# Graph network edge scores, segment softmax and neighbour aggregation over a graph

A Trainium2 kernel in raw Bass, and a series of changes to it. Each change is traced through the code, then its result is given.

The kernel runs a graph network in phases, each with its own semaphores, buffers and one block per engine. In `score_pass` the edges come in 104 batches of eight tiles: Pool gathers source rows, SP loads destination windows, the vector engine builds one-hot tiles in `hot`, PE transposes them into `pT`, the scalar engine copies them to `hotT`, and PE multiplies them with the windows into `pK`, which `meet` combines with the gathered rows. `hot`, `hotT`, `rows`, `winr` and `pK` have two halves, while `pT` has one copy. Counting semaphores order the engines: `s_hot`, `s_tr`, `s_hotT` and `s_dst` follow a batch through its stages, and `s_used` gives a half of `pK` back. Layer 1 also runs an MLP on each edge and accumulates node degrees in `pD`.

## The inputs

The reference program's inputs, by name, type and shape:

~~~text
x: float32 [6250, 128]
src: int32 [106250]
dst: int32 [106250]
edge_weight: float32 [106250]
L0_gnn_Wq: float32 [128, 128]
L0_gnn_bq: float32 [128]
L0_gnn_Wk: float32 [128, 128]
L0_gnn_bk: float32 [128]
L0_gnn_Wv: float32 [128, 128]
L0_gnn_bv: float32 [128]
L0_gnn_Ws: float32 [128, 128]
L0_gnn_bs: float32 [128]
L0_gnn_Wg: float32 [384, 1]
L0_gnn_bg: float32 [1]
L0_gnn_gamma: float32 [128]
L0_gnn_beta: float32 [128]
L0_gnn_alpha: float32 []
L1_gnn_mlp_w1: float32 [256, 64]
L1_gnn_mlp_b1: float32 [64]
L1_gnn_mlp_w2: float32 [64, 1]
L1_gnn_mlp_b2: float32 [1]
L1_gnn_conv_w: float32 [128, 128]
L1_gnn_conv_b: float32 [128]
L2_gnn_W1: float32 [128, 128]
L2_gnn_b1: float32 [128]
L2_gnn_W2: float32 [128, 128]
L2_gnn_b2: float32 [128]
L3_gnn_W: float32 [4, 128, 32]
L3_gnn_a_l: float32 [4, 32, 1]
L3_gnn_a_r: float32 [4, 32, 1]
L3_gnn_bias: float32 [128]
~~~

## The kernel

This version passes the check below. Parts that the changes do not touch are left out, as marked.

~~~python
import concourse.bass as bass
from concourse import mybir
from contextlib import ExitStack
fp32 = mybir.dt.float32
i32 = mybir.dt.int32
ALU = mybir.AluOpType
ACT = mybir.ActivationFunctionType
AX = mybir.AxisListType.X
P = 128
N = 6250
E = 106250
F = 128
H = 4
D = F // H
NB = -(-N // P)
NTAIL = N - (NB - 1) * P
NPAD = NB * P
TB = 8
T = -(-E // (P * 32)) * 32
EP = T * P
BATCHES = T // TB
ROUNDS = BATCHES // 2
ROWS = NPAD + P
GB = 7
GROUPS = NB // GB
CH = 32
CT = T // CH
CE = CT * P
BIG = 1e30
SCALE = 1.0 / float(D) ** 0.5
assert NB % GB == 0 and T % CH == 0 and BATCHES % 2 == 0
class Chain:
    def __init__(self, eng, sem, start=0):
        self.eng, self.sem, self.start, self.n = eng, sem, start, 0
    def link(self, ins):
        self.n += 1
        ins.then_inc(self.sem, 1)
        self.eng.wait_ge(self.sem, self.start + self.n)
class Phase(ExitStack):
    def __init__(self, nc):
        super().__init__()
        self.nc, self.sems = nc, []
    def __exit__(self, *exc):
        if self.sems and exc[0] is None:
            self.nc.clear_and_free_semaphores(self.sems)
            self.nc.all_engine_barrier()
        return super().__exit__(*exc)
def gnn_kernel(nc, a, out):
    ctx = ExitStack()
    def sb(name, shape, dt=fp32, where=None):
        return (where or ctx).enter_context(nc.sbuf_tensor(name, shape, dt))
    def ps(where, name, shape):
        return where.enter_context(nc.psum_tensor(name, shape, fp32))
    def sem(where, name):
        s = nc.alloc_semaphore(name)
        where.sems.append(s)
        return s
    def dram(name, shape):
        return nc.dram_tensor(name, shape, fp32, kind="Internal").ap()
# ... lines 60 to 67 left out
    with ctx:
# ... lines 69 to 89 left out
        def of_batch(n):
            return score[:].rearrange("p (h t) -> p t h", h=H)[:, bass.ds(n * TB, TB), :]
        def bcast(v, n):
            return bass.AP(tensor=v.tensor, offset=v.offset, ap=[[0, P], [1, n]])
        with Phase(nc) as cx:
# ... lines 95 to 106 left out
            s_wa = sem(cx, "s_wa")
            pW = ps(cx, "pW", [P, 2, F])
            with nc.Block() as block:
                @block.sync
# ... lines 111 to 140 left out
                        for h in range(H):
                            sp.dma_start(att[h * D:(h + 1) * D, k * H + h:k * H + h + 1], a[name][h]).then_inc(s_att, 16)
                    tabs = (tab_qv, tab_k, tab_a, tab_b, tab_row, tab_wh, tab_er)
                    for t in tabs:
                        sp.dma_start(t[NPAD:ROWS, :], zero[:, 0:t.shape[1]]).then_inc(s_pad, 16)
                    sp.wait_ge(s_ld, 16 * len(loads))
                    sp.wait_ge(s_att, 16 * 2 * H)
                    sp.wait_ge(s_pad, 16 * len(tabs))
                    sp.wait_ge(s_in, 16 * 5)
                @block.gpsimd
                def _(pool):
                    nc.gpsimd.iota(iota[:], [[1, P]], base=0, channel_multiplier=0,
                                   allow_small_or_imprecise_dtypes=True).then_inc(s_io, 1)
                    nc.gpsimd.memset(ident[:], 0.0).then_inc(s_io, 1)
                    pool.wait_ge(s_io, 2)
                    nc.gpsimd.affine_select(out=ident[:], in_=ident[:], compare_op=ALU.not_equal, fill=1.0,
                                            base=0, pattern=[[-1, P]], channel_multiplier=1).then_inc(s_io, 1)
                @block.vector
                def _(dve):
                    nc.vector.memset(x_nat[:, NB - 1, :], 0.0)
                    nc.vector.memset(att[:], 0.0)
                    nc.vector.memset(b_gate[:], 0.0)
                    nc.vector.memset(zero[:], 0.0).then_inc(s_zero, 1)
                    nc.vector.memset(local[:], 0.0)
                    nc.vector.memset(base[:], 0)
                    nc.vector.memset(ones[:], 1.0).then_inc(s_set, 1)
                    dve.wait_ge(s_in, 16 * 5)
                    dve.wait_ge(s_set, 1)
                    nc.vector.tensor_tensor(local[:, 0:T], dst_pt[:], base_all[:], ALU.subtract)
                    nc.vector.tensor_copy(base[0:1, 0:T], dst_pt[0:1, :])
                    dve.wait_ge(s_ld, 16 * 29)
                    nc.vector.tensor_tensor(wgs[:, 0, :], wg[:, 0, :], wg[:, 2, :], ALU.add)
                    nc.vector.tensor_tensor(wgs[:, 1, :], wg[:, 1, :], wg[:, 2, :], ALU.subtract)
                    dve.wait_ge(s_gatT, 1)
                    nc.vector.tensor_copy(gatT[:], pW[:, 0, :]).then_inc(s_gatc, 1)
                    dve.wait_ge(s_wa, 1)
                    nc.vector.tensor_copy(w_of["gat"][:, F:F + 2 * H], pW[:, 1, 0:2 * H])
                @block.tensor
                def _(pe):
                    pe.wait_ge(s_ld, 16 * 29)
                    pe.wait_ge(s_io, 3)
                    nc.tensor.transpose(pW[:, 0, :], w_of["gat"][:, 0:F], ident[:]).then_inc(s_gatT, 1)
                    pe.wait_ge(s_gatc, 1)
                    pe.wait_ge(s_att, 16 * 2 * H)
                    nc.tensor.matmul(pW[:, 1, 0:2 * H], gatT[:], att[:], start=True, stop=True).then_inc(s_wa, 1)
        def onehot(dst, n):
            return nc.vector.tensor_tensor(dst, iota[:].unsqueeze(1).to_broadcast([P, TB, P]),
                                           local[:, bass.ds(n * TB, TB)].unsqueeze(2).to_broadcast([P, TB, P]),
                                           ALU.is_equal)
        def score_pass(layer):
            table, win = {0: (tab_qv, tab_k), 1: (tab_a, tab_b), 3: (tab_wh, tab_er)}[layer]
            RW, WW = table.shape[1], win.shape[1]
            spills = layer != 1
            v0 = F if layer == 0 else 0
            with Phase(nc) as cx:
                L = f"l{layer}_"
                idx = sb(L + "idx", [P, 2 * TB], i32, cx)
                rows = sb(L + "rows", [P, 2 * TB, RW], fp32, cx)
                hot = sb(L + "hot", [P, 2, TB, P], fp32, cx)
                hotT = sb(L + "hotT", [P, 2, TB, P], fp32, cx)
                winr = sb(L + "winr", [P, 2 * TB, WW], fp32, cx)
                pT = ps(cx, L + "pT", [P, TB, P])
                pK = ps(cx, L + "pK", [P, 2, TB, WW])
                s_rows = [sem(cx, L + f"s_rows{b}") for b in range(2)]
                s_win = [sem(cx, L + f"s_win{b}") for b in range(2)]
                s_spill = [sem(cx, L + f"s_spill{b}") for b in range(2)]
                s_idx = sem(cx, L + "s_idx")
                s_used = sem(cx, L + "s_used")
                s_hot = sem(cx, L + "s_hot")
                s_tr = sem(cx, L + "s_tr")
                s_hotT = sem(cx, L + "s_hotT")
                s_dst = sem(cx, L + "s_dst")
                s_chain = sem(cx, L + "s_chain")
                s_ew = sem(cx, L + "s_ew")
                if layer == 1:
                    pre = sb(L + "pre", [P, 2, TB, WW], fp32, cx)
                    act = sb(L + "act", [P, 2, TB, WW], fp32, cx)
                    logit = sb(L + "logit", [P, 2, TB], fp32, cx)
                    lo = sb(L + "lo", [P, 2, TB, P], fp32, cx)
                    hi = sb(L + "hi", [P, 2, TB, 2 * NB], fp32, cx)
                    dst_i = sb(L + "dst_i", [P, T], i32, cx)
                    dst_d = sb(L + "dst_d", [P, T], i32, cx)
                    dlo, dhi = acc[:, 0, 0:T], acc[:, 1, 0:T]
                    zer = sb(L + "zer", [P, P], fp32, cx)
                    pD = ps(cx, L + "pD", [P, 2 * NB])
                    s_dl = sem(cx, L + "s_dl")
                    s_pre = s_used
                    s_act = sem(cx, L + "s_act")
                    s_logit = sem(cx, L + "s_logit")
                    s_edge = sem(cx, L + "s_edge")
                    s_hi = sem(cx, L + "s_hi")
                    s_count = sem(cx, L + "s_count")
                    s_deg = sem(cx, L + "s_deg")
                    s_dend = sem(cx, L + "s_dend")
                    s_sqrt = sem(cx, L + "s_sqrt")
                    s_zer = sem(cx, L + "s_zer")
                if layer == 0:
                    prod = sb(L + "prod", [P, 2, TB, F], fp32, cx)
                if layer == 3:
                    lin = sb(L + "lin", [P, 2, TB, H], fp32, cx)
                    lnw = sb(L + "lnw", [P, T], fp32, cx)
                    s_lin = sem(cx, L + "s_lin")
                    s_lnc = sem(cx, L + "s_lnc")
                    s_lnw = sem(cx, L + "s_lnw")
                with nc.Block() as block:
                    @block.sync
                    def _(sp):
                        if layer == 1:
                            sp.dma_start(dst_i[:], a["dst_pt"]).then_inc(s_dl, 16)
                            sp.sem_inc(s_deg, 2)
                        if layer == 3:
                            sp.dma_start(lnw[:], a["ew_pt"]).then_inc(s_ew, 16)
                        sp.sem_inc(s_dst, 2)
                        for b in range(2):
                            sp.sem_inc(s_spill[b], 16)
                        regs = [sp.alloc_register(L + f"win{u}") for u in range(TB)]
                        def load_windows(n, b):
                            sp.load(regs, base[0:1, bass.ds(n * TB, TB)])
                            sp.wait_ge(s_dst, n + 1)
                            for u in range(TB):
                                at = sp.snap(regs[u], min_val=0, max_val=N)
                                sp.dma_start(winr[:, b * TB + u, :], win[bass.ds(at, P), :]).then_inc(s_win[b], 16)
                        def store_values(n, b, i):
                            sp.wait_ge(s_rows[b], i * (16 * TB) + 16 * TB)
                            sp.dma_start(spill[:, bass.ds(n * TB, TB), :], rows[:, b * TB:(b + 1) * TB, v0:v0 + F]
                                         ).then_inc(s_spill[b], 16)
                        load_windows(0, 0)
                        with sp.Fori(0, ROUNDS) as i:
                            for b in range(2):
                                load_windows(i * 2 + b + 1, 1 - b)
                                if spills:
                                    store_values(i * 2 + b, b, i)
                        if spills:
                            for b in range(2):
                                sp.wait_ge(s_spill[b], 16 * (ROUNDS + 1))
                        sp.wait_ge(s_win[0], 16 * TB * (ROUNDS + 1))
                    @block.gpsimd
                    def _(pool):
                        pool.sem_inc(s_used, 2)
                        with pool.Fori(0, ROUNDS) as i:
                            for b in range(2):
                                pool.wait_ge(s_used, i * 2 + b + 1)
                                if spills:
                                    pool.wait_ge(s_spill[b], i * 16 + 16)
                                nc.gpsimd.tensor_copy(idx[:, b * TB:(b + 1) * TB],
                                                      src_idx[:, bass.ds((i * 2 + b) * TB, TB)]).then_inc(s_idx, 1)
                                pool.wait_ge(s_idx, 1)
                                pool.wait_ge(s_idx, i * 2 + b + 1)
                                for u in range(b * TB, (b + 1) * TB):
                                    nc.gpsimd.indirect_dma_start(
                                        rows[:, u, :], None, table,
                                        bass.IndirectOffsetOnAxis(idx[:, u:u + 1], 0)).then_inc(s_rows[b], 16)
                    @block.tensor
                    def _(pe):
                        def turn(n, b):
                            pe.wait_ge(s_hot, n + 1)
                            for u in range(TB):
                                last = nc.tensor.transpose(pT[:, u, :], hot[:, b, u, :], ident[:])
                            last.then_inc(s_tr, 1)
                        if layer == 1:
                            pe.wait_ge(s_zer, 1)
                            nc.tensor.matmul(pD[:], zer[:], zer[:, 0:2 * NB], start=True, stop=False)
                        def spread(n, b, i):
                            pe.wait_ge(s_win[b], i * (16 * TB) + 16 * TB)
                            pe.wait_ge(s_used, n + 1)
                            for u in range(TB):
                                last = nc.tensor.matmul(pK[:, b, u, :], hotT[:, b, u, :], winr[:, b * TB + u, :],
                                                        start=True, stop=True)
                            last.then_inc(s_dst, 1)
                        def degrees(n, b):
                            pe.wait_ge(s_hi, n + 1)
                            for u in range(TB):
                                last = nc.tensor.matmul(pD[:], lo[:, b, u, :], hi[:, b, u, :], start=False, stop=False)
                            last.then_inc(s_deg, 1)
                        def step(n, b, i):
                            pe.wait_ge(s_hotT, n + 1)
                            turn(n + 1, 1 - b)
                            spread(n, b, i)
                        turn(0, 0)
                        step(0, 0, 0)
                        with pe.Fori(0, ROUNDS - 1) as i:
                            step(i * 2 + 1, 1, i)
                            if layer == 1:
                                degrees(i * 2, 0)
                            step(i * 2 + 2, 0, i + 1)
                            if layer == 1:
                                degrees(i * 2 + 1, 1)
                        step(BATCHES - 1, 1, ROUNDS - 1)
                        if layer == 1:
                            degrees(BATCHES - 2, 0)
                            degrees(BATCHES - 1, 1)
                            nc.tensor.matmul(pD[:], zer[:], zer[:, 0:2 * NB], start=False, stop=True
                                             ).then_inc(s_dend, 1)
                    @block.scalar
                    def _(act_e):
                        def copy_turned(n, b):
                            act_e.wait_ge(s_tr, n + 1)
                            act_e.wait_ge(s_dst, n + 1)
                            nc.scalar.activation(hotT[:, b, 0:4, :], pT[:, 0:4, :], ACT.Copy)
                            nc.scalar.activation(hotT[:, b, 4:8, :], pT[:, 4:8, :], ACT.Copy).then_inc(s_hotT, 1)
                        if layer == 3:
                            act_e.wait_ge(s_lnc, 1)
                            nc.scalar.activation(lnw[:], lnw[:], ACT.Ln).then_inc(s_lnw, 1)
                        copy_turned(0, 0)
                        with act_e.Fori(0, ROUNDS) as i:
                            for b in range(2):
                                n = i * 2 + b
                                copy_turned(n + 1, 1 - b)
                                if layer == 1:
                                    act_e.wait_ge(s_pre, n + 3)
                                    nc.scalar.activation(act[:, b], pre[:, b], ACT.Gelu).then_inc(s_act, 1)
                                    act_e.wait_ge(s_logit, n + 1)
                                    nc.scalar.activation(score[:, bass.ds(n * TB, TB)], logit[:, b], ACT.Sigmoid,
                                                         bias=col[:, 0:1]).then_inc(s_edge, 1)
                        if layer == 1:
                            act_e.wait_ge(s_dend, 2)
                            nc.scalar.activation(dinv[:], dinv[:], ACT.Sqrt).then_inc(s_sqrt, 1)
                    @block.vector
                    def _(dve):
                        if layer == 1:
                            nc.vector.memset(zer[:], 0.0).then_inc(s_zer, 1)
                            dve.wait_ge(s_dl, 16)
                            pc = Chain(dve, s_ew)
                            pc.link(nc.vector.tensor_scalar(dst_d[:], dst_i[:], P - 1, None, ALU.bitwise_and))
                            pc.link(nc.vector.tensor_copy(dlo, dst_d[:]))
                            pc.link(nc.vector.tensor_scalar(dst_d[:], dst_i[:], 7, None, ALU.logical_shift_right))
                            pc.link(nc.vector.tensor_copy(dhi, dst_d[:]))
                        if layer == 3:
                            dve.wait_ge(s_ew, 16)
                            nc.vector.tensor_scalar(lnw[:], lnw[:], 1e-8, None, ALU.max).then_inc(s_lnc, 1)
                            dve.wait_ge(s_lnw, 1)
                        onehot(hot[:, 0], 0).then_inc(s_hot, 1)
                        def meet(n, b, i):
                            rb = rows[:, b * TB:(b + 1) * TB, :]
                            dve.wait_ge(s_dst, n + 2)
                            onehot(hot[:, 1 - b], n + 1).then_inc(s_hot, 1)
                            dve.wait_ge(s_dst, n + 3)
                            dve.wait_ge(s_rows[b], i * (16 * TB) + 16 * TB)
                            if layer == 0:
                                for g in range(2):
                                    nc.vector.tensor_tensor(prod[:, b, 4 * g:4 * g + 4, :], rb[:, 4 * g:4 * g + 4, 0:F],
                                                            pK[:, b, 4 * g:4 * g + 4, :], ALU.mult).then_inc(s_chain, 1)
                                dve.wait_ge(s_chain, 2)
                                dve.wait_ge(s_chain, n * 2 + 2)
                                nc.vector.tensor_reduce(
                                    of_batch(n), prod[:, b].rearrange("p t (h d) -> p t h d", d=D), AX, ALU.add
                                ).then_inc(s_used, 1)
                            if layer == 1:
                                nc.vector.tensor_tensor(pre[:, b], rb, pK[:, b], ALU.add).then_inc(s_pre, 1)
                            if layer == 3:
                                nc.vector.tensor_tensor(lin[:, b], rb[:, :, F:F + H], pK[:, b], ALU.add
                                                        ).then_inc(s_chain, 1)
                                dve.wait_ge(s_chain, n * 2 + 1)
                                nc.vector.scalar_tensor_tensor(lin[:, b], lin[:, b], 0.2, lin[:, b],
                                                               ALU.mult, ALU.max).then_inc(s_chain, 1)
                                dve.wait_ge(s_chain, n * 2 + 2)
                                nc.vector.tensor_tensor(
                                    of_batch(n), lin[:, b],
                                    lnw[:, bass.ds(n * TB, TB)].unsqueeze(2).to_broadcast([P, TB, H]), ALU.add
                                ).then_inc(s_used, 1)
                        def mlp_out(n, b):
                            dve.wait_ge(s_act, n + 1)
                            nc.vector.tensor_tensor(act[:, b], act[:, b],
                                                    row_of["mlp"][:, 0:WW].unsqueeze(1).to_broadcast([P, TB, WW]), ALU.mult
                                                    ).then_inc(s_chain, 1)
                            dve.wait_ge(s_chain, n + 1)
                            nc.vector.tensor_reduce(logit[:, b], act[:, b], AX, ALU.add).then_inc(s_logit, 1)
                        def degree_operands(n, b):
                            dve.wait_ge(s_deg, n + 1)
                            nc.vector.tensor_tensor(
                                lo[:, b], iota[:].unsqueeze(1).to_broadcast([P, TB, P]),
                                dlo[:, bass.ds(n * TB, TB)].unsqueeze(2).to_broadcast([P, TB, P]), ALU.is_equal)
                            nc.vector.tensor_tensor(
                                hi[:, b, :, NB:2 * NB], iota[:, 0:NB].unsqueeze(1).to_broadcast([P, TB, NB]),
                                dhi[:, bass.ds(n * TB, TB)].unsqueeze(2).to_broadcast([P, TB, NB]),
                                ALU.is_equal).then_inc(s_count, 1)
                            dve.wait_ge(s_edge, n + 1)
                            dve.wait_ge(s_count, n + 1)
                            nc.vector.tensor_tensor(
                                hi[:, b, :, 0:NB], hi[:, b, :, NB:2 * NB],
                                score[:, bass.ds(n * TB, TB)].unsqueeze(2).to_broadcast([P, TB, NB]),
                                ALU.mult).then_inc(s_hi, 1)
                        if layer == 1:
                            meet(0, 0, 0)
                            mlp_out(0, 0)
                            with dve.Fori(0, ROUNDS - 1) as i:
                                meet(i * 2 + 1, 1, i)
                                degree_operands(i * 2, 0)
                                mlp_out(i * 2 + 1, 1)
                                meet(i * 2 + 2, 0, i + 1)
                                degree_operands(i * 2 + 1, 1)
                                mlp_out(i * 2 + 2, 0)
                            meet(BATCHES - 1, 1, ROUNDS - 1)
                            degree_operands(BATCHES - 2, 0)
                            mlp_out(BATCHES - 1, 1)
                            degree_operands(BATCHES - 1, 1)
                        else:
                            with dve.Fori(0, ROUNDS) as i:
                                for b in range(2):
                                    meet(i * 2 + b, b, i)
                        if layer == 1:
                            dve.wait_ge(s_dend, 1)
                            nc.vector.tensor_scalar(dinv[:], pD[:], 1.0, None, ALU.add).then_inc(s_dend, 1)
                            dve.wait_ge(s_sqrt, 1)
                            nc.vector.reciprocal(dinv[:], dinv[:])
        def softmax(layer):
            scale, eps = (SCALE, 0.0) if layer == 0 else (1.0, 1e-8)
            with Phase(nc) as cx:
                L = f"x{layer}_"
# ... lines 450 to 460 left out
                init = sb(L + "init", [P, 4], fp32, cx)
                pB = ps(cx, L + "pB", [P, CT, P])
                pR = ps(cx, L + "pR", [P, 4 * P])
                s_dc = sem(cx, L + "s_dc")
                s_turn = sem(cx, L + "s_turn")
# ... lines 466 to 479 left out
                with nc.Block() as block:
                    @block.sync
                    def _(sp):
                        for h in range(H):
                            sp.dma_start(dchunk[h * CH:(h + 1) * CH, :],
                                         bass.AP(tensor=a["dst_line"].tensor, offset=0, ap=[[CE, CH], [1, CE + 2]])
                                         ).then_inc(s_dc, 16)
                        sp.wait_ge(s_dc, 16 * H)
                    @block.tensor
                    def _(pe):
                        for j in range(CT):
                            last = nc.tensor.transpose(pB[:, j, :], by_chunk[:, j], ident[:])
                        last.then_inc(s_turn, 1)
                        pe.wait_ge(s_whole, 1)
                        for k in range(2):
                            last = nc.tensor.matmul(pR[0:1, k * P:(k + 1) * P], whole[:, k:k + 1], ident[:],
                                                    start=True, stop=True)
                        last.then_inc(s_rowg, 1)
                        for k, (buf, at) in enumerate(ends):
                            pe.wait_ge(s_end, k + 1)
                            nc.tensor.matmul(pR[0:1, 2 * P:3 * P], buf[:, at:at + 1], ident[:], start=True, stop=True
                                             ).then_inc(s_row, 1)
                            pe.wait_ge(s_car, k + 1)
                            o = k % 2
                            nc.tensor.matmul(pR[:, 3 * P:3 * P + 1], carry[0:1, k, o:o + P], ones[:],
                                             start=True, stop=True).then_inc(s_init, 1)
                        pe.wait_ge(s_w, 1)
                        for j in range(CT):
                            last = nc.tensor.transpose(pB[:, j, :], lg[:, j * P:(j + 1) * P], ident[:])
                        last.then_inc(s_back, 1)
                    @block.scalar
                    def _(act_e):
                        act_e.wait_ge(s_turn, 1)
                        for j in range(0, CT, 4):
                            m = min(4, CT - j)
                            last = nc.scalar.activation(lg[:, j * P:(j + m) * P].rearrange("p (j e) -> p j e", e=P),
                                                        pB[:, j:j + m, :], ACT.Copy)
                        last.then_inc(s_lg, 1)
                        act_e.wait_ge(s_diff, 1)
                        nc.scalar.activation(lg[:], lg[:], ACT.Exp, scale=scale).then_inc(s_exp, 1)
                        act_e.wait_ge(s_back, 1)
                        for j in range(0, CT, 4):
                            m = min(4, CT - j)
                            nc.scalar.activation(by_chunk[:, j:j + m], pB[:, j:j + m, :], ACT.Copy)
                    @block.vector
                    def _(dve):
# ... lines 526 to 551 left out
                        dve.wait_ge(s_lg, 1)
                        segment_scan(0, fw, lg[:], brk, rowp, ALU.add, ALU.max, -BIG)
                        segment_scan(1, bw[:], fw, brk, rowp, ALU.add, ALU.max, -BIG)
                        nc.vector.tensor_tensor(lg[:], lg[:], bw[:], ALU.subtract).then_inc(s_diff, 1)
                        dve.wait_ge(s_exp, 1)
                        segment_scan(2, fw, lg[:], same, rowg, ALU.mult, ALU.add, 0.0)
                        segment_scan(3, bw[:], fw, brk, rowp, ALU.add, ALU.max, -BIG)
                        if eps:
                            c.link(nc.vector.tensor_scalar(bw[:], bw[:], eps, None, ALU.add))
                        c.link(nc.vector.reciprocal(bw[:], bw[:]))
                        nc.vector.tensor_tensor(lg[:], lg[:], bw[:], ALU.mult).then_inc(s_w, 1)
        def aggregate(name, weights, gather):
            with Phase(nc) as cx:
                L = name + "_"
# ... lines 566 to 568 left out
                wrow = sb(L + "wrow", [P, 2 * TB, F], fp32, cx) if weights else rows
                pA = ps(cx, L + "pA", [P, 2, TB, P])
                s_rows = [sem(cx, L + f"s_rows{b}") for b in range(2)]
                s_idx = sem(cx, L + "s_idx")
# ... lines 573 to 586 left out
                with nc.Block() as block:
                    @block.gpsimd
                    def _(pool):
                        pool.sem_inc(s_wrow, 2)
                        if not gather:
                            with pool.Fori(0, ROUNDS) as i:
                                for b in range(2):
                                    pool.wait_ge(s_sum, i * 2 + b + 1)
                                    pool.wait_ge(s_rows[b], 16)
                                    pool.wait_ge(s_rows[b], i * 16 + 16)
                                    weigh(nc.gpsimd, i * 2 + b, b).then_inc(s_wrow, 1)
                        if gather:
                            with pool.Fori(0, ROUNDS) as i:
                                for b in range(2):
                                    pool.wait_ge(s_free, i * 2 + b + 1)
                                    nc.gpsimd.tensor_copy(idx[:, b * TB:(b + 1) * TB],
                                                          src_idx[:, bass.ds((i * 2 + b) * TB, TB)]).then_inc(s_idx, 1)
                                    pool.wait_ge(s_idx, 1)
                                    pool.wait_ge(s_idx, i * 2 + b + 1)
                                    for u in range(b * TB, (b + 1) * TB):
                                        nc.gpsimd.indirect_dma_start(
                                            rows[:, u, :], None, tab_row,
                                            bass.IndirectOffsetOnAxis(idx[:, u:u + 1], 0)).then_inc(s_rows[b], 16)
                    @block.sync
                    def _(sp):
                        if not gather:
                            with sp.Fori(0, ROUNDS) as i:
                                for b in range(2):
                                    sp.wait_ge(s_free, i * 2 + b + 1)
                                    sp.dma_start(rows[:, b * TB:(b + 1) * TB, :],
                                                 spill[:, bass.ds((i * 2 + b) * TB, TB), :]).then_inc(s_rows[b], 16)
                    per_batch = 16 * TB if gather else 16
                    @block.tensor
                    def _(pe):
                        with pe.Fori(0, ROUNDS) as i:
                            for b in range(2):
                                n = i * 2 + b
                                pe.wait_ge(s_hot, n + 1)
                                if weights:
                                    pe.wait_ge(s_wrow, n + 3)
                                else:
                                    pe.wait_ge(s_rows[b], i * per_batch + per_batch)
                                for u in range(TB):
                                    last = nc.tensor.matmul(pA[:, b, u, :], wrow[:, b * TB + u, :], hot[:, b, u, :],
                                                            start=True, stop=True)
                                last.then_inc(s_sum, 1)
                    @block.vector
                    def _(dve):
                        regs = [dve.alloc_register(L + f"at{u}") for u in range(TB)]
                        def prepare(n, b, i):
                            dve.wait_ge(s_sum, n + 1)
                            onehot(hot[:, b], n).then_inc(s_hot, 1)
                            if weights and gather:
                                dve.wait_ge(s_rows[b], i * per_batch + per_batch)
                                weigh(nc.vector, n, b).then_inc(s_wrow, 1)
                        def add_windows(n, b):
                            dve.load(regs, base[0:1, bass.ds(n * TB, TB)])
                            dve.wait_ge(s_sum, n + 3)
                            for u in range(TB):
                                at = dve.snap(regs[u], min_val=0, max_val=N)
                                dve.wait_ge(s_add, n * TB + u + 1)
                                nc.vector.tensor_tensor(acc[:, u % 2, bass.ds(at, P)], acc[:, u % 2, bass.ds(at, P)],
                                                        pA[:, b, u, :], ALU.add).then_inc(s_add, 1)
                        dve.sem_inc(s_sum, 2)
                        nc.vector.memset(acc[:], 0.0).then_inc(s_add, 2)
                        prepare(0, 0, 0)
                        with dve.Fori(0, ROUNDS - 1) as i:
                            prepare(i * 2 + 1, 1, i)
                            add_windows(i * 2, 0)
                            prepare(i * 2 + 2, 0, i + 1)
                            add_windows(i * 2 + 1, 1)
                        prepare(BATCHES - 1, 1, ROUNDS - 1)
                        add_windows(BATCHES - 2, 0)
                        add_windows(BATCHES - 1, 1)
        def node_phase(kind):
            cols = w_of[kind].shape[1] if kind in w_of else 0
# ... lines 663 to 666 left out
            SW = {"in": 3 * F, "gate": F, "gat": F + 2 * H}.get(kind, 1)
            RING = 4
            with Phase(nc) as cx:
                L = kind + "_"
# ... lines 671 to 683 left out
                slab = sb(L + "slab", [P, 2, GB, SW], fp32, cx)
                pA = ps(cx, L + "pA", [P, 8, P])
                pH = ps(cx, L + "pH", [P, 8, P])
                pG = ps(cx, L + "pG", [P, RING, 4 * F])
                s_c = sem(cx, L + "s_c")
                s_stage = sem(cx, L + "s_stage")
# ... lines 690 to 705 left out
                def rows_of(table, g, c0, c1):
                    return table[0:NPAD, c0:c1].rearrange("(b p) c -> p b c", p=P)[:, bass.ds(g * GB, GB), :]
# ... lines 708 to 711 left out
                def groups(eng, body):
                    with eng.Fori(0, (GROUPS - 3) // 2) as i:
                        for b in range(2):
                            body(i * 2 + b, b, i)
                    for g in range(GROUPS - 3, GROUPS):
                        body(g, g % 2, g // 2)
                def there(g, n=0):
                    return not isinstance(g, int) or g + n < GROUPS
                assert GROUPS % 2 == 1
                with nc.Block() as block:
                    @block.sync
                    def _(sp):
                        sp.sem_inc(s_st[0], 16)
                        sp.sem_inc(s_st[1], 16)
                        sp.sem_inc(s_ht, 2)
                        sp.sem_inc(s_hT, 1)
                        sp.sem_inc(s_mm, GB)
                        sp.sem_inc(s_sums, 1)
                        sp.sem_inc(s_read, 1)
                        sp.sem_inc(s_ev, RING)
                        def store(g, b, i):
                            if kind == "out":
                                sp.wait_ge(s_x, g + 1)
                                if there(g, 1):
                                    sp.dma_start(out[0:(NB - 1) * P, :].rearrange("(b p) f -> p b f", p=P)
                                                 [:, bass.ds(g * GB, GB), :],
                                                 x_nat[:, bass.ds(g * GB, GB), :]).then_inc(s_st[b], 16)
                                else:
                                    sp.dma_start(out[g * GB * P:(NB - 1) * P, :].rearrange("(b p) f -> p b f", p=P),
                                                 x_nat[:, g * GB:NB - 1, :]).then_inc(s_st[b], 16)
                                    sp.dma_start(out[(NB - 1) * P:N, :], x_nat[0:NTAIL, NB - 1, :]
                                                 ).then_inc(s_st[1 - b], 16)
                                return
                            sp.wait_ge(s_ev, g * GB + GB + RING)
                            for table, c0, c1, at in stores:
                                of = slab[:, b, :, at:at + c1 - c0] if slabbed else keep[:, bass.ds(g * GB, GB), :]
                                sp.dma_start(rows_of(table, g, c0, c1), of).then_inc(s_st[b], 16)
                        groups(sp, store)
                        m = max(len(stores), 1)
                        sp.wait_ge(s_st[0], 16 + 16 * m * (GROUPS + 1) // 2)
                        sp.wait_ge(s_st[1], 16 + 16 * m * (GROUPS // 2) + (16 if kind == "out" else 0))
                    @block.gpsimd
                    def _(pool):
                        if kind == "gate":
                            def skip_part(g, b, i):
                                pool.wait_ge(s_read, 1)
                                pool.wait_ge(s_read, g + 1)
                                nc.gpsimd.tensor_tensor(gskip[:, b], keep[:, bass.ds(g * GB, GB), :],
                                                        wgs[:, 0, :].unsqueeze(1).to_broadcast([P, GB, F]), ALU.mult
                                                        ).then_inc(s_skip, 1)
                            groups(pool, skip_part)
                    @block.scalar
                    def _(ae):
                        def stage(g):
                            if sums:
                                ae.wait_ge(s_sums, g + 1)
                                nc.scalar.activation(accs[:], acc[:, :, bass.ds(g * (GB * P), GB * P)], ACT.Copy
                                                     ).then_inc(s_stage, 1)
# ... lines 770 to 837 left out
                    def _(dve):
                        steps = {"in": 3, "gate": 14, "gcn": 4, "mid": 0, "gat": 5, "out": 0}[kind]
                        def over_blocks(v):
                            return v.unsqueeze(1).to_broadcast([P, GB, F])
# ... lines 842 to 856 left out
                        def first(g, b):
# ... lines 858 to 867 left out
                            if kind == "gate":
# ... lines 869 to 883 left out
                                c.link(nc.vector.tensor_scalar(tmp[:], tm2[:], 0.0, col[:, 2:3], ALU.min, ALU.mult))
                                c.link(nc.vector.scalar_tensor_tensor(tmp[:], tm2[:], 0.0, tmp[:], ALU.max, ALU.add))
                            if kind in ("gcn", "mid", "gat"):
                                to = hb[:, b] if kind == "mid" else tmp[:]
# ... lines 888 to 894 left out
                                if kind == "mid":
                                    dve.wait_ge(s_read, g + 2)
                                    dve.sem_inc(s_h, 1)
                                    return
                                dve.wait_ge(s_read, g + 2)
                                if kind == "gat":
                                    c.link(nc.vector.scalar_tensor_tensor(tmp[:], tmp[:], 0.1, tmp[:], ALU.mult, ALU.max))
                            if kind == "out":
                                nc.vector.tensor_tensor(xi, agg, over_blocks(row_of["out"][:]), ALU.add).then_inc(s_x, 1)
                                dve.wait_ge(s_x, g + 1)
                                dve.sem_inc(s_read, 1)
                                return
                            if kind != "in":
# ... lines 908 to 943 left out
                    def _(dve):
                        nc.vector.tensor_tensor(keep[:], keep[:], dinv[:, 0:NB].unsqueeze(2).to_broadcast([P, NB, F]),
                                                ALU.mult).then_inc(s_sc, 1)
                    @block.sync
                    def _(sp):
                        sp.wait_ge(s_sc, 1)
                        sp.dma_start(tab_row[0:NPAD, :].rearrange("(b p) f -> p b f", p=P), keep[:]).then_inc(s_tb, 16)
                        sp.wait_ge(s_tb, 16)
# ... lines 952 to 968 left out
_WEIGHTS = ['L0_gnn_Wq', 'L0_gnn_bq', 'L0_gnn_Wk', 'L0_gnn_bk', 'L0_gnn_Wv', 'L0_gnn_bv', 'L0_gnn_Ws', 'L0_gnn_bs',
# ... lines 970 to 972 left out
def kernel(**inputs):
# ... lines 974 to 977 left out
    def by_tile(v, fill):
        line = _np.full(EP, fill, v.dtype)
        line[:E] = v
        return _np.ascontiguousarray(line.reshape(T, P).T)
# ... lines 982 to 991 left out
    args = {n: nc.dram_tensor("in_" + n, v.shape, _mybir.dt.from_np(v.dtype), kind="ExternalInput").ap()
            for n, v in arrays.items()}
    out = nc.dram_tensor("out_0", (N, F), _mybir.dt.float32, kind="ExternalOutput").ap()
# ... lines 995 to 998 left out
~~~

## The check

Each version is built for the chip and then run in the instruction-level simulator with its race detector on. The run must end, and the outputs must be finite and agree with the reference within bounds. A version can fail by a data race (a PSUM bank conflict among them), a semaphore race, a deadlock, NaN or inf, wrong values, a read of memory that it has not written, or a refusal by the build. The simulator fills memory that was never written with NaN and refuses most reads of bytes that still belong to an earlier tile.

## Change 1, to the kernel above

~~~diff
--- before.py
+++ after.py
@@ -200,7 +200,7 @@
                 hotT = sb(L + "hotT", [P, 2, TB, P], fp32, cx)
                 winr = sb(L + "winr", [P, 2 * TB, WW], fp32, cx)
                 pT = ps(cx, L + "pT", [P, TB, P])
-                pK = ps(cx, L + "pK", [P, 2, TB, WW])
+                pK = ps(cx, L + "pK", [P, 2, TB, max(WW, F // 2)])[:, :, :, 0:WW]
                 s_rows = [sem(cx, L + f"s_rows{b}") for b in range(2)]
                 s_win = [sem(cx, L + f"s_win{b}") for b in range(2)]
                 s_spill = [sem(cx, L + f"s_spill{b}") for b in range(2)]
@@ -314,18 +314,16 @@
                             last.then_inc(s_deg, 1)
                         def step(n, b, i):
                             pe.wait_ge(s_hotT, n + 1)
+                            spread(n, b, i)
                             turn(n + 1, 1 - b)
-                            spread(n, b, i)
                         turn(0, 0)
                         step(0, 0, 0)
+                        step(1, 1, 0)
                         with pe.Fori(0, ROUNDS - 1) as i:
-                            step(i * 2 + 1, 1, i)
-                            if layer == 1:
-                                degrees(i * 2, 0)
-                            step(i * 2 + 2, 0, i + 1)
-                            if layer == 1:
-                                degrees(i * 2 + 1, 1)
-                        step(BATCHES - 1, 1, ROUNDS - 1)
+                            for b in range(2):
+                                step(i * 2 + b + 2, b, i + 1)
+                                if layer == 1:
+                                    degrees(i * 2 + b, b)
                         if layer == 1:
                             degrees(BATCHES - 2, 0)
                             degrees(BATCHES - 1, 1)
@@ -334,7 +332,7 @@
                     @block.scalar
                     def _(act_e):
                         def copy_turned(n, b):
-                            act_e.wait_ge(s_tr, n + 1)
+                            act_e.wait_ge(s_tr, n + 2)
                             act_e.wait_ge(s_dst, n + 1)
                             nc.scalar.activation(hotT[:, b, 0:4, :], pT[:, 0:4, :], ACT.Copy)
                             nc.scalar.activation(hotT[:, b, 4:8, :], pT[:, 4:8, :], ACT.Copy).then_inc(s_hotT, 1)
@@ -345,10 +343,11 @@
                         with act_e.Fori(0, ROUNDS) as i:
                             for b in range(2):
                                 n = i * 2 + b
-                                copy_turned(n + 1, 1 - b)
                                 if layer == 1:
                                     act_e.wait_ge(s_pre, n + 3)
                                     nc.scalar.activation(act[:, b], pre[:, b], ACT.Gelu).then_inc(s_act, 1)
+                                copy_turned(n + 1, 1 - b)
+                                if layer == 1:
                                     act_e.wait_ge(s_logit, n + 1)
                                     nc.scalar.activation(score[:, bass.ds(n * TB, TB)], logit[:, b], ACT.Sigmoid,
                                                          bias=col[:, 0:1]).then_inc(s_edge, 1)
@@ -369,6 +368,7 @@
                             dve.wait_ge(s_ew, 16)
                             nc.vector.tensor_scalar(lnw[:], lnw[:], 1e-8, None, ALU.max).then_inc(s_lnc, 1)
                             dve.wait_ge(s_lnw, 1)
+                        dve.sem_inc(s_tr, 1)
                         onehot(hot[:, 0], 0).then_inc(s_hot, 1)
                         def meet(n, b, i):
                             rb = rows[:, b * TB:(b + 1) * TB, :]
~~~

In `score_pass`, the change runs `spread` before `turn`, pads `pK`, peels a second `step`, moves `degrees` and `copy_turned` later, and shifts the `s_tr` count by one. Two things are to be checked: whether PE, scalar and vector waits in layer 1 form no cycle among `degrees`, `copy_turned` and `degree_operands`, and whether `spread` never writes a `pK` bank that `meet` is reading.

On PE, `degrees(n - 2)` follows `step(n)` and needs `degree_operands(n - 2)`, which the vector engine runs before `meet(n)`. `degree_operands(n)` waits for `s_deg` at `n + 1`, the preset 2 plus `degrees` through `n - 2`; PE reaches that call once `meet(n)` has posted its `onehot`. `copy_turned(n + 1, 1 - b)` follows `Gelu` of batch n, hence `meet(n)`, hence `spread(n)`. It also needs `turn(n + 1)`, which, after `spread(n)`, is held only by the `onehot` of `meet(n)`. With the vector increment its `s_tr` wait counts exactly that turn. Each wait points to work already ahead of it, and 2 + 2 × 51 gives 104 steps, so there is no circle.

In layer 0 a half of `pK` is 8 × 128 × 4 = 4,096 bytes, two banks. In layer 3 the 64-column blocks make it 2,048 bytes, one bank. Neighbouring batches never share one. In layer 1, `spread(n + 1)` needs `copy_turned(n + 1, 1 - b)`, behind `act_e.wait_ge(s_pre, n + 3)`, which the read in `meet(n)` posts. The same half returns through `s_used`.

Verdict: it passes the check.

Result: the version passed the check.

## Change 2, to the kernel above

~~~diff
--- before.py
+++ after.py
@@ -349,6 +349,8 @@
                                 if layer == 1:
                                     act_e.wait_ge(s_pre, n + 3)
                                     nc.scalar.activation(act[:, b], pre[:, b], ACT.Gelu).then_inc(s_act, 1)
+                                copy_turned(n + 1, 1 - b)
+                                if layer == 1:
                                     act_e.wait_ge(s_logit, n + 1)
                                     nc.scalar.activation(score[:, bass.ds(n * TB, TB)], logit[:, b], ACT.Sigmoid,
                                                          bias=col[:, 0:1]).then_inc(s_edge, 1)
~~~

The change adds a call of `copy_turned(n + 1, 1 - b)` after the `Gelu` step in the scalar loop, beside the call already at the top of the body. Two things are to be checked: whether `s_hotT` at `n + 1` still means that batch `n` alone has been copied, and whether `pT` still holds batch `n + 1` whenever `copy_turned` reads it.

The added call stands outside `if layer == 1:`, so every layer runs it. Each call ends in `.then_inc(s_hotT, 1)`: `copy_turned(0, 0)` makes 1, and body 0 then makes 2 and 3 from batch 1 twice. `pe.wait_ge(s_hotT, n + 1)` for n = 2 therefore passes with batch 2 uncopied, and the count no longer names a batch.

The first call of body 0 already brings `s_hotT` to 2. That lets `step(1, 1, i)` go on to `turn(2, 0)`, which may overwrite `pT` before the second call has read batch 1.

A nearer fault is met first, in layer 0. The first call writes `hotT[:, 1, 0:4, :]`; the second writes the same bytes directly behind it. Its waits, `s_tr` at 2 and `s_dst` at 2, were already met before the first write, and the scalar engine never waits on `s_hotT`. Nothing orders the second write after the end of the first, which is a data race. On a chip this rewrite of equal values alone does no harm; the miscount does.

Verdict: it fails with a data race.

Result: the version failed with a data race.

~~~text
RaceCondition: Single-core race (core 0)
WRITE(l0_hotT) without proper synchronization with prior op WRITE(l0_hotT) which is Activation instruction #73, but this WRITE is only synchronized with Activation instructions through #72.
Prior Instruction I-1392 : ACT Activation wait:S[l0_s_dst]>=R[Activation_tmp_1388] out=[dt.float32@l0_hotT_set+1024:[[2048, 128], [1, 512]]] in=[dt.float32@l0_pT_set:[[1024, 128], [1, 512]], 0, 1, 0] func=ActivationFunctionType.Copy 
Current Instruction I-1396 : ACT Activation wait:S[l0_s_dst]>=R[Activation_tmp_1388] out=[dt.float32@l0_hotT_set+1024:[[2048, 128], [1, 512]]] in=[dt.float32@l0_pT_set:[[1024, 128], [1, 512]], 0, 1, 0] func=ActivationFunctionType.Copy 
~~~

## Change 3, to the kernel above

~~~diff
--- before.py
+++ after.py
@@ -251,6 +251,7 @@
                         if layer == 3:
                             sp.dma_start(lnw[:], a["ew_pt"]).then_inc(s_ew, 16)
                         sp.sem_inc(s_dst, 2)
+                        sp.sem_inc(s_tr, 1)
                         for b in range(2):
                             sp.sem_inc(s_spill[b], 16)
                         regs = [sp.alloc_register(L + f"win{u}") for u in range(TB)]
@@ -334,7 +335,7 @@
                     @block.scalar
                     def _(act_e):
                         def copy_turned(n, b):
-                            act_e.wait_ge(s_tr, n + 1)
+                            act_e.wait_ge(s_tr, n + 2)
                             act_e.wait_ge(s_dst, n + 1)
                             nc.scalar.activation(hotT[:, b, 0:4, :], pT[:, 0:4, :], ACT.Copy)
                             nc.scalar.activation(hotT[:, b, 4:8, :], pT[:, 4:8, :], ACT.Copy).then_inc(s_hotT, 1)
~~~

The change has the sync engine add one to `s_tr` at the start of each pass and raises the wait in `copy_turned` from `n + 1` to `n + 2`. Two things are to be checked: whether `s_tr` at `n + 2` means exactly that `turn(n)` has finished writing `pT`, and whether the sync engine's increment is safe in any order against those of the tensor engine.

`turn(n)` adds one on its last transpose, so PE's share after it is `n + 1`, and with the sync engine's one the total is `n + 2`. `copy_turned(n, b)` waits for that number. Without the sync engine's one, `n + 2` would need `turn(n + 1)`. That turn stands behind `pe.wait_ge(s_hotT, n + 1)`, which the copy of batch n posts after its own wait. Both contributions are therefore required, and `pT` holds batch n when it is read.

`sp.sem_inc(s_tr, 1)` follows `sp.sem_inc(s_dst, 2)`, with no wait of the sync engine in front of it, so it always arrives. If it comes first, the count goes 1 and then 2 with `turn(0)`. If `turn(0)` comes first, the count goes 1 and then 2 with the sync engine. The copy of batch 0 passes only at 2 in either order, and from there every increment is PE's and is held behind the previous copy. `meet` waits on `s_dst` and never on `s_tr`, so no wait can be met by a different set of increments.

Verdict: it passes the check.

Result: the version passed the check.

## Change 4, on top of change 3

~~~diff
--- before.py
+++ after.py
@@ -200,7 +200,7 @@
                 hotT = sb(L + "hotT", [P, 2, TB, P], fp32, cx)
                 winr = sb(L + "winr", [P, 2 * TB, WW], fp32, cx)
                 pT = ps(cx, L + "pT", [P, TB, P])
-                pK = ps(cx, L + "pK", [P, 2, TB, WW])
+                pK = ps(cx, L + "pK", [P, 2, TB, max(WW, F // 2)])[:, :, :, 0:WW]
                 s_rows = [sem(cx, L + f"s_rows{b}") for b in range(2)]
                 s_win = [sem(cx, L + f"s_win{b}") for b in range(2)]
                 s_spill = [sem(cx, L + f"s_spill{b}") for b in range(2)]
@@ -251,7 +251,6 @@
                         if layer == 3:
                             sp.dma_start(lnw[:], a["ew_pt"]).then_inc(s_ew, 16)
                         sp.sem_inc(s_dst, 2)
-                        sp.sem_inc(s_tr, 1)
                         for b in range(2):
                             sp.sem_inc(s_spill[b], 16)
                         regs = [sp.alloc_register(L + f"win{u}") for u in range(TB)]
@@ -315,8 +314,8 @@
                             last.then_inc(s_deg, 1)
                         def step(n, b, i):
                             pe.wait_ge(s_hotT, n + 1)
+                            spread(n, b, i)
                             turn(n + 1, 1 - b)
-                            spread(n, b, i)
                         turn(0, 0)
                         step(0, 0, 0)
                         with pe.Fori(0, ROUNDS - 1) as i:
@@ -370,6 +369,7 @@
                             dve.wait_ge(s_ew, 16)
                             nc.vector.tensor_scalar(lnw[:], lnw[:], 1e-8, None, ALU.max).then_inc(s_lnc, 1)
                             dve.wait_ge(s_lnw, 1)
+                        dve.sem_inc(s_tr, 1)
                         onehot(hot[:, 0], 0).then_inc(s_hot, 1)
                         def meet(n, b, i):
                             rb = rows[:, b * TB:(b + 1) * TB, :]
~~~

The change pads each half of `pK`, moves the one-time increment of `s_tr` from the sync engine to the vector engine, and runs `spread` before `turn` in `step`. Two things are to be checked: whether `spread(n + 1)` and the reads of `pK` in `meet(n)` always fall in different PSUM banks, and whether `s_dst` at `n + 2` still implies that `turn(n - 1)` has read `hot[:, 1 - b]`.

`spread(n + 1)` now precedes `turn(n + 2)`, so it waits for `s_hotT` at `n + 2`, its windows, and `s_used` at `n + 2`, which covers `meet(n - 1)`. It may run while `meet(n)` reads. They use opposite halves of `pK`. In layer 0 a half is 8 × 128 × 4 = 4,096 bytes, two banks. For any `WW` up to 64, layer 3's 4 included, the block is 64 columns and a half is 2,048 bytes, one bank; a wider block that fits beside `pT` and keeps each matmul in one bank is 128. `pT` fills two banks exactly, so the halves start on bank boundaries. `spread(n + 2)` waits for `meet(n)` through `s_used`.

`s_dst` at `n + 2` is the preset 2 plus `spread` through `n - 1`. `turn(n - 1)` ends `step(n - 2)`, ahead of `spread(n - 1)` on PE. The Trainium skill's TensorE page says that matmuls complete in program order, so that turn has read `hot[:, 1 - b]`. The vector increment precedes the `onehot` that releases `turn(0)`, so `copy_turned` at `n + 2` still means `turn(n)`.

Verdict: it passes the check.

Result: the version passed the check.

## Change 5, on top of change 3

~~~diff
--- before.py
+++ after.py
@@ -315,8 +315,8 @@
                             last.then_inc(s_deg, 1)
                         def step(n, b, i):
                             pe.wait_ge(s_hotT, n + 1)
+                            spread(n, b, i)
                             turn(n + 1, 1 - b)
-                            spread(n, b, i)
                         turn(0, 0)
                         step(0, 0, 0)
                         with pe.Fori(0, ROUNDS - 1) as i:
@@ -373,7 +373,7 @@
                         onehot(hot[:, 0], 0).then_inc(s_hot, 1)
                         def meet(n, b, i):
                             rb = rows[:, b * TB:(b + 1) * TB, :]
-                            dve.wait_ge(s_dst, n + 2)
+                            dve.wait_ge(s_tr, n + 1)
                             onehot(hot[:, 1 - b], n + 1).then_inc(s_hot, 1)
                             dve.wait_ge(s_dst, n + 3)
                             dve.wait_ge(s_rows[b], i * (16 * TB) + 16 * TB)
~~~

The change runs `spread` before `turn` in `step` and makes the first wait in `meet` one on `s_tr` at `n + 1`. Two things are to be checked: whether `s_tr` at `n + 1`, with the sync engine's increment counted, frees `hot[:, 1 - b]`, and whether `spread(n + 1)` cannot write a PSUM bank of `pK` while `meet(n)` reads it, layer 3 included.

`sp.sem_inc(s_tr, 1)` waits for nothing. In layer 0 `turn(0)` waits only for `s_hot` at 1 and then adds one to `s_tr` from PE. Neither is ordered against the other. `meet(0)` now executes `dve.wait_ge(s_tr, n + 1)`, that is 1, and either increment can bring the count there, since PE is not held behind this wait. The wait does not name its producer, which is a semaphore race in layer 0. On a chip this wait would lose nothing, as `hot[:, 1]` has no reader yet; later waits do need `turn(n - 1)`, because `turn(1)` stands behind the copy of batch 0, which waits for 2.

The second place is also broken. In layer 3 `WW` is 4, so `pK` has 2 × 8 × 4 × 4 = 256 bytes in one bank. `spread(n + 1)` now precedes `turn(n + 2)` and waits for `s_used` at `n + 2`, only `meet(n - 1)`, so it can write that bank while `meet(n)` reads it. Layer 0 has two banks per half and is the earlier pass, so the semaphore race is met first.

Verdict: it fails with a semaphore race.

Result: the version failed with a semaphore race.

~~~text
SemaphoreRace: PE (I-1270) increments semaphore 109:l0_s_tr from 1 to 2 and is not ordered after DVE (I-10752)'s wait for it >= 1, which can be met by SP (I-945) (incremented it to 1) and also by this update: on hardware the wait may pass after either.
~~~
